# A change to a kernel

A Trainium2 kernel in Tile for eight cores. Each change is traced through the code before it is run; then its result is given, and at the end why.

## The inputs

From the reference program:

~~~python
kernel_name = 'mk_recurrent_d2_jaxref_r8_7eacc9'
~~~

The reference program's inputs, by name, type and shape, before any split over the cores:

~~~text
L0_attn_x: bfloat16 [4, 512, 128]
L0_attn_Wq: bfloat16 [128, 128]
L0_attn_Wk: bfloat16 [128, 128]
L0_attn_Wv: bfloat16 [128, 128]
L0_attn_Wo: bfloat16 [128, 128]
L0_attn_bo: bfloat16 [128]
L0_attn_wk_comp: bfloat16 [16]
L0_attn_wv_comp: bfloat16 [16]
L0_attn_pe: bfloat16 [16, 128]
L0_attn_Wg: bfloat16 [128, 3]
L0_attn_bg: bfloat16 [3]
L0_ffn_W1: bfloat16 [8, 128, 512]
L0_ffn_b1: bfloat16 [8, 512]
L0_ffn_W2: bfloat16 [8, 512, 128]
L0_ffn_b2: bfloat16 [8, 128]
L0_ffn_Wr: bfloat16 [128, 8]
L0_ffn_br: bfloat16 [8]
L1_attn_ln_w: bfloat16 [128]
L1_attn_ln_b: bfloat16 [128]
L1_attn_W_qkv: bfloat16 [128, 384]
L1_attn_b_qkv: bfloat16 [384]
L1_attn_W_proj: bfloat16 [128, 128]
L1_attn_b_proj: bfloat16 [128]
L1_ffn_gate_w: bfloat16 [128, 8]
L1_ffn_gate_b: bfloat16 [8]
L1_ffn_w1: bfloat16 [8, 128, 512]
L1_ffn_b1: bfloat16 [8, 512]
L1_ffn_w2: bfloat16 [8, 512, 128]
L1_ffn_b2: bfloat16 [8, 128]
~~~

## The kernel

This version passes the check below. Parts that the changes do not touch are left out, as marked.

~~~python
import contextlib
import functools
import ml_dtypes
import numpy as np
import concourse.bass as bass
import concourse.tile as tile
from concourse import mybir
from concourse.libnrt import (
    PhysicalAddress,
    get_dma_mask_from_physical,
    logical_to_physical_core_id,
)
F32 = mybir.dt.float32
BF = mybir.dt.bfloat16
U32 = mybir.dt.uint32
AF = mybir.ActivationFunctionType
ALU = mybir.AluOpType
AX = mybir.AxisListType
BIG = 1.0e30
SCALE = float(1.0 / np.sqrt(8.0))
EPS = 1e-5
GROUPS = [list(range(8))]
ACT_SET = 6
def input_shard_spec():
    return {"L0_attn_x": (("core_a", "core_b"), None, None)}
def _bf(a):
    return np.ascontiguousarray(a.astype(ml_dtypes.bfloat16))
@functools.cache
def _tables():
# ... lines 30 to 33 left out
    for half in range(2):
        pos = np.concatenate([(1 - half) * 256 + np.arange(256), half * 256 + np.arange(256)])
        ang = pos[:, None].astype(np.float32) * inv[None, :]
        C, S = np.cos(ang), np.sin(ang)
        cs.append(np.concatenate([C.T[f_of_d], S.T[f_of_d]], axis=1))
        r = np.arange(32)[:, None]
        mk = np.zeros((32, 8, 96), np.float32)
        kk = np.arange(64)[None, :]
        n = np.arange(32)[None, :]
        for j in range(8):
            ok = (kk <= r + 32) & (kk > r)
# ... lines 45 to 49 left out
        mask.append(np.tile(mk.reshape(32, 768), (4, 1)))
        stab.append(half * 256 + 32 * np.arange(8)[None, :] + (d % 32)[:, None])
    ang = np.arange(512)[:, None].astype(np.float32) * inv[None, :]
    trig = np.concatenate([np.cos(ang), np.sin(ang)], axis=1).reshape(4, 128, 8).transpose(1, 0, 2)
    ident = np.eye(128, dtype=np.float32)
    rep = np.zeros((128, 128), np.float32)
    for i in range(4):
        for c in range(4):
            rep[32 * i + np.arange(32), 32 * c + np.arange(32)] = -BIG
    A = np.zeros((128, 4, 112), np.float32)
    for i in range(4):
        for j in range(4):
            A[32 * i + 3 * j + 0, j, 0:64] = 1
            A[32 * i + 3 * j + 1, j, 64:96] = 1
            A[32 * i + 3 * j + 2, j, 96:112] = 1
    c4 = np.arange(4)[None, :]
    hm = (((d % 32) // 8)[:, None] == c4).astype(np.float32)
    em = ((d % 32)[:, None] == (8 * c4 + 8) % 32).astype(np.float32)
    fm = (f_of_d[:, None] == c4).astype(np.float32)
    ind = ((d // 16)[:, None] == np.arange(8)[None, :]).astype(np.float32)
    ind16 = (d[:, None] == (d % 16)[None, :]).astype(np.float32)
    com_a = np.concatenate([ident, ind16, hm, fm, ind, trig.reshape(128, 32)], axis=1)
    com_b = np.concatenate([rep, A.reshape(128, 448)], axis=1)
    cneg = np.tile((-1e-30 * (np.arange(8) + 1))[None, :], (128, 1))
    iota8 = np.tile(np.arange(8)[None, :], (128, 1))
    kk16 = np.tile((np.arange(16) % 8)[None, :], (128, 1))
    com_f32 = np.concatenate([cneg, iota8, kk16, hm, em, ident[:, 0:8]], axis=1)
    half_f32 = np.stack([np.concatenate([com_f32, t], axis=1) for t in stab]).astype(np.float32)
    return _bf(np.stack(cs)), _bf(np.stack(mask)), half_f32, _bf(com_a), _bf(com_b)
def _ranks(arm):
    base = arm.logical - arm.logical % 8
    phys = [logical_to_physical_core_id(base + q, arm.node_id_4, trn_type="TRN2") for q in range(8)]
    return arm.logical % 8, phys
def _target(arm, rank):
    me, phys = _ranks(arm)
    pa = PhysicalAddress.from_phys(phys[rank], node_id=arm.node_id_4)
    return dict(
        pid=pa.pnc,
        routing_id=pa.rid,
        dma_engine_mask=get_dma_mask_from_physical(int(arm) % 128, phys[rank]),
    )
def kernel(tc, ins, outs):
# ... lines 92 to 103 left out
    with sb_cm as sb:
        cnt = [0]
        pools = {}
        def T(shape, dt=BF, name=None):
            cnt[0] += 1
            return sb.tile(list(shape), dt, name=f"{name or 't'}_{cnt[0]}")
        def psum(tag):
            def alloc(shape, dt=F32):
                cnt[0] += 1
                return pools[tag].tile(list(shape), dt, name=f"{tag}_{cnt[0]}", tag=tag)
            return alloc
        PS, PF, ACC = psum("ps"), psum("pf"), psum("acc")
        EP, RP, OX, FB = psum("ep"), psum("rp"), psum("ox"), psum("ff")
        def mm(o, l, r, start, stop, chk=False):
            return te.matmul(o, l, r, start=start, stop=stop, skip_group_check=not chk)
        x_in = ins["L0_attn_x"]
# ... lines 120 to 127 left out
        )
        ident = com[:, 0:128]
        ind16 = com[:, 128:256]
        hm = com[:, 256:260]
# ... lines 132 to 142 left out
        cneg, iota8, kk16 = hf[:, 0:8], hf[:, 8:16], hf[:, 16:32]
        hm32, em32, id8, spos = hf[:, 32:36], hf[:, 36:40], hf[:, 40:48], hf[:, 48:56]
        sc.dma_start(out=W3[:, 256:384], in_=ins["L0_attn_Wv"][:, :])
        W1s, W2s = [], []
# ... lines 147 to 149 left out
        def load_w(L, n1, n2):
            for hh in range(2):
                es = slice(4 * hh, 4 * hh + 4)
                nc.sync.dma_start(out=W1s[L][:, es, :], in_=ins[n1][es, :, :].rearrange("e p h -> p e h"))
            for hh in range(2):
                es = slice(4 * hh, 4 * hh + 4)
                nc.sync.dma_start(
                    out=W2s[L][:, es, :, :], in_=ins[n2][es, :, :].rearrange("e (p c) d -> p e c d", c=4)
                )
# ... lines 159 to 209 left out
        b2o = T([128, 128], BF, "b2o")
        onerow = ident[:, 0:1].to_broadcast([128, 128])
        rwp = T([128, 2, 128], BF, "rwp")
        v.memset(rwp[:], 0.0)
# ... lines 214 to 229 left out
        every = nc.dram_tensor("gathered", [1792, 128], BF)
# ... lines 231 to 236 left out
        def rsqrt(var, rows, scale=1.0, bias=EPS, sgn=-0.5, name="rs"):
            l = T([128, rows], F32, name + "l")
            bt = T([128, 1], F32, name + "b")
            v.memset(bt[:], bias)
            sc.activation(l[:], var, AF.Ln, scale=scale, bias=bt[:])
            r = T([128, rows], F32, name)
            sc.activation(r[:], l[:], AF.Exp, scale=sgn)
            return r, l
# ... lines 245 to 250 left out
        bcol = T([128, 2], F32, "bcol")
        bqm = T([128, 4], F32, "bqm")
        x1 = T([128, 2, 128], F32, "x1")
        xnT = T([128, 512], BF, "xnT")
        def l0():
# ... lines 256 to 261 left out
            rstd, _ = rsqrt(mv[:, :, 1], 4, name="rstd0")
            v.tensor_scalar(w3sp[:, :, 0], w3p[:, :, 1], -1.0, None, ALU.mult)
            v.tensor_copy(w3sp[:, :, 1], w3p[:, :, 0])
            wcx = PS([128, 2])
# ... lines 266 to 277 left out
            RT = T([128, 4, 72], BF, "RT")
# ... lines 279 to 285 left out
            for t in range(4):
                te.transpose(xTp[:, 128 * t : 128 * t + 128], xn[:, t, :], ident)
            v.tensor_copy(RT[:, :, 64:72], wblk[:, 1, :].unsqueeze(1).to_broadcast([128, 4, 8]))
            Gp = PS([128, 4, 80])
# ... lines 290 to 296 left out
            G = T([128, 8, 4, 8], BF, "G")
# ... lines 298 to 309 left out
            Up = ACC([128, 4, 32])
            mm(Up[:], W3[:, 128:256], G[:, 0:4, :, :], True, False)
            mm(Up[:], W3s[:, 128:256], G[:, 4:8, :, :], False, True)
            Uq = ACC([128, 4])
            mm(Uq[:], W3[:, 0:128], Gqs[:, 0:4], True, False)
            mm(Uq[:], W3s[:, 0:128], Gqs[:, 4:8], False, True)
            lgp = PF([128, 2, 11])
            for t in range(2):
                mm(lgp[:, t, :], xnT[:, 256 + 128 * t : 384 + 128 * t], Wgr[:], True, False)
                mm(lgp[:, t, :], onerow, rowb[:, 0:11], False, True)
            kp = PS([128, 512])
            mm(kp[:], W3[:, 128:256], xnT[:], True, True)
# ... lines 322 to 336 left out
            kcs = T([128, 48], BF, "kcs")
            v.tensor_scalar(kcs[:, 0:32], ckf[:], pecs[:], None, ALU.add)
            qsb = T([128, 1], BF, "qsb")
            v.tensor_copy(qsb[:], qsum[:])
# ... lines 341 to 353 left out
            qT = T([128, 256], BF, "qT")
            v.tensor_tensor(qT[:], q12[:, 0, :], q12[:, 1, :], ALU.add)
            qk_s = T([128, 2, 512], BF, "k12")
            pos = T([128, 2, 8], F32, "pos")
            v.scalar_tensor_tensor(
# ... lines 359 to 362 left out
                ALU.mult,
                ALU.add,
            )
            v.tensor_tensor(qk_s[:, 0, :], kps[:, 0, :], Ct, ALU.mult)
            v.tensor_tensor(qk_s[:, 1, :], kps[:, 1, :], St, ALU.mult)
            kT = T([128, 512], BF, "kT")
            v.tensor_tensor(kT[:], qk_s[:, 0, :], qk_s[:, 1, :], ALU.add)
            kall = T([128, 8, 112], BF, "kall")
            hT = T([128, 8, 4, 256], BF, "hT0")
# ... lines 372 to 377 left out
            for i in range(2):
                idx = g.value_load(ix8[0:1, i : i + 1], min_val=0, max_val=31)
                cols.append((idx * 16 + (1 - half) * 256) % 512)
            g.tensor_scalar(qbd[:, :, 3, :], qv, hm32[:, 3:4], None, ALU.mult)
            for i in range(2):
                g.tensor_copy(
# ... lines 384 to 402 left out
            g.memset(wpad[:], 0.0)
            def ups(*chunks, on="A", pool=None):
                for ch in chunks:
                    e, c2 = divmod(ch, 2)
                    hp = (pool or PF)([128, 2, 256])
                    fold = ch < 8
                    for k in range(2):
                        c = 2 * c2 + k
                        if fold:
                            mm(
                                hp[:, k, :], b1v[:, :, c], ident[:, e : e + 1].to_broadcast([128, 256]),
                                True, False,
                            )
                        mm(hp[:, k, :], w1v[:, e, :, c], xnT[:, 256:512], not fold, True)
# ... lines 417 to 420 left out
                    for k in range(2):
                        bias = b1f[:, e, 2 * c2 + k : 2 * c2 + k + 1]
                        if on == "A":
                            sc.activation(ho[:, k, :], hp[:, k, :], AF.Relu, bias=bias)
                        else:
                            v.tensor_scalar(ho[:, k, :], hp[:, k, :], bias, 0.0, ALU.add, ALU.max)
            sc.activation(kall[:, :, 64:96], kcs[:, 0:32].unsqueeze(1).to_broadcast([128, 8, 32]), AF.Copy)
            ups(0, 1)
            for c in range(1, 3):
                sc.activation(qbd[:, :, c, :], qv, AF.Copy, scale=hm32[:, c : c + 1])
            v.tensor_tensor(
                msk2[:, :, 96:112],
# ... lines 433 to 437 left out
            v.tensor_copy(kall[:, :, 32:64], kT[:, 256:512].rearrange("p (j k) -> p j k", j=8))
            v.tensor_scalar(qbd[:, :, 0, :], qv, hm32[:, 0:1], None, ALU.mult)
            def down(t, eh, pool):
                yp = pool([128, 4, 128])
# ... lines 442 to 458 left out
            def vproj0(hh):
                vp = ACC([64, 4, 128])
                for k in range(4):
                    j = 4 * hh + k
                    mm(vp[:, k, :], xnT[:, 224 + 32 * j : 288 + 32 * j], W3[:, 256:384], True, True)
                sc.activation(
                    Vw[:, 4 * hh : 4 * hh + 4, :, 0:8],
                    vp[:].rearrange("p j (h d) -> p j h d", h=16),
                    AF.Copy,
                )
# ... lines 469 to 471 left out
            def rows(t):
                rps[t] = [PS([128, 4, 112]) for _ in range(4)]
                for i, P in enumerate(G4):
                    mm(rps[t][i][:], rep[P, :], msk2[P, 4 * t : 4 * t + 4, :], True, False)
                for k in range(4):
                    j = 4 * t + k
                    for i, P in enumerate(G4):
                        mm(
                            rps[t][i][:, k, :],
                            qbd[P, j].rearrange("p c q -> p (c q)"),
                            kall[P, j, :],
                            False,
                            k == 3,
                        )
            def rmax(t, i):
                v.tensor_reduce(
                    R4[t][:, i, :, :],
                    rps[t][i][:].rearrange("p j (s k) -> p j s k", k=16),
                    AX.X,
                    ALU.max,
                )
            def mneg(t):
                R = R4[t]
# ... lines 495 to 506 left out
            def ntr(t):
                nTp = ACC([128, 128], BF)
                te.transpose(nTp[:], negm0[t][:].rearrange("p i r -> p (i r)"), ident)
                return nTp
            def ncopy(nTp):
                nT = T([128, 128], BF, "nT")
                v.tensor_copy(nT[:], nTp[:])
                return nT
            def l0_sc(t, nT):
                tps = [PS([112, 4, 128]) for _ in range(4)]
                for k in range(4):
                    j = 4 * t + k
                    for i, P in enumerate(G4):
                        mm(tps[i][:, k, :], Aseg[P, k, :], nT[P, :], k == 0, False)
                    for i, P in enumerate(G4):
                        mm(tps[i][:, k, :], msk2[P, j, :], rep[P, :], False, False)
                    for i, P in enumerate(G4):
                        mm(
                            tps[i][:, k, :],
                            kall[P, j, :],
                            qbd[P, j].rearrange("p c q -> p (c q)"),
                            False,
                            k == 3,
                        )
                return tps
            def l0_exp(t, tps):
                PT = T([112, 4, 4, 4, 32], BF, "PT")
                for i in range(4):
                    sc.activation(
                        PT[:, i, :, :, :].rearrange("p c j q -> p j c q"),
                        tps[i][:].rearrange("p j (c q) -> p j c q", c=4),
                        AF.Exp,
                        scale=SCALE,
                    )
                return PT
# ... lines 542 to 571 left out
            def l0_norm(t, ow, ocs):
                den = T([128, 3, 16], F32, "den")
                ocv = ocs[:].rearrange("p h (s k) -> p s h k", s=2)
                v.tensor_scalar(den[:, 0:2, :], ocv[:, :, :, 8], 1e-30, None, ALU.max)
                v.tensor_scalar(den[:, 2, :], ow[:, :, 8], 1e-30, None, ALU.max)
                v.reciprocal(den[:], den[:])
                v.tensor_tensor(
# ... lines 579 to 591 left out
            def l0_add(o3):
                o01 = T([128, 128], BF, "o01")
                fl = o3[:].rearrange("p s h d -> p s (h d)")
                v.tensor_tensor(o01[:], fl[:, 0], fl[:, 1], ALU.add)
                v.tensor_tensor(o01[:], o01[:], fl[:, 2], ALU.add)
                return o01
            def l0_proj(t, o01):
                oTp = PS([128, 128], BF)
                te.transpose(oTp[:], o01[:], ident)
                v.tensor_copy(oT[:, 128 * t : 128 * t + 128], oTp[:])
                s0 = PS([128, 128])
                mm(s0[:], onerow, rowb[:, 16:144], True, False)
                mm(s0[:], oT[:, 128 * t : 128 * t + 128], Wo[:], False, True)
                return s0
            ups(2, pool=ACC)
            sr = T([128, 2, 8], F32, "sr")
            v.tensor_tensor(sr[:], lgs[:, :, 3:11], cneg.unsqueeze(1).to_broadcast([128, 2, 8]), ALU.max)
# ... lines 609 to 619 left out
            v.tensor_tensor(rmask[:], sr[:], m8[:, :, 1:2].to_broadcast([128, 2, 8]), ALU.is_ge)
            rows(0)
            for i in range(4):
                rmax(0, i)
            rex = T([128, 2, 8], F32, "rex")
            sc.activation(rex[:], rd[:], AF.Exp)
            gex = T([128, 2, 3], F32, "gex")
            sc.activation(gex[:], glg[:], AF.Exp)
            vcp = ACC([128, 128])
            mm(vcp[:], xcs[:], W3[:, 256:384], True, False)
            mm(vcp[:], wvp[:], pe[:], False, True)
            sc.activation(Vcs[64:96, :, 0:8], vcp[64:96, :].rearrange("p (h d) -> p h d", h=16), AF.Copy)
            sc.activation(Vcs[96:112, :, 9:17], vcp[96:112, :].rearrange("p (h d) -> p h d", h=16), AF.Copy)
            vproj0(0)
            vproj0(1)
            ups(3, 4, 5)
            mneg(0)
            v.tensor_tensor(rex[:], rex[:], rmask[:], ALU.mult)
            gsm = T([128, 2], F32, "gsm")
            v.reduce_sum(gsm[:], gex[:], axis=AX.X)
            rows(1)
            nTp0 = ntr(0)
            rmax(1, 0)
            nT0 = ncopy(nTp0)
            for i in range(1, 4):
                rmax(1, i)
            ups(6, 7, 8, 9, 10)
            mneg(1)
            rsum = T([128, 2], F32, "rsum")
            v.reduce_sum(rsum[:], rex[:], axis=AX.X)
            v.reciprocal(gsm[:], gsm[:])
            v.reciprocal(rsum[:], rsum[:])
            gat = T([128, 2, 3], F32, "gat")
            v.tensor_tensor(gat[:], gex[:], gsm[:].unsqueeze(2).to_broadcast([128, 2, 3]), ALU.mult)
            v.tensor_tensor(
                rwp[:, :, 0:8], rex[:], rsum[:].unsqueeze(2).to_broadcast([128, 2, 8]), ALU.mult
            )
            down(0, 0, ACC)
            ups(11)
            tps0 = l0_sc(0, nT0)
            nTp1 = ntr(1)
            PT0 = l0_exp(0, tps0)
            rwTp = ACC([128, 256], BF)
            for t in range(2):
                te.transpose(rwTp[:, 128 * t : 128 * t + 128], rwp[:, t, :], ident)
            nT1 = ncopy(nTp1)
            rwT = T([128, 256], BF, "rwT")
            v.tensor_copy(rwT[:], rwTp[:])
            ups(14, 15, on="D")
            ups(12, 13)
            tps1 = l0_sc(1, nT1)
            PT1 = l0_exp(1, tps1)
            oo0 = l0_pv(0, PT0)
            o3_0 = l0_norm(0, *oo0)
            down(1, 0, PF)
            o01_0 = l0_add(o3_0)
            down(0, 1, PF)
            oo1 = l0_pv(1, PT1)
            o3_1 = l0_norm(1, *oo1)
            down(1, 1, PF)
            s0_0 = l0_proj(0, o01_0)
            o01_1 = l0_add(o3_1)
            lnw32 = T([128, 1], F32, "lnw32")
            g.tensor_copy(lnw32[:], lnwb[:, 0:1])
            g.tensor_scalar(Wl[:], Wqkv[:], lnw32[:], None, ALU.mult)
            y0 = ACC([128, 2, 128])
            for t in range(2):
                mm(y0[:, t, :], rwT[:, 128 * t : 128 * t + 128], b2pad[:], t == 0, False)
            for e4 in range(2):
                for t in range(2):
                    for e in range(4 * e4, 4 * e4 + 4):
                        mm(y0[:, t, :], ident, ys0[:, t, e, :], False, e == 7)
            e1 = T([128, 2, 128], F32, "g0e")
            yc = T([128, 2, 128], F32, "g0y")
            v.tensor_scalar(yc[:], y0[:], -40.0, None, ALU.max)
            sc.activation(e1[:], yc[:], AF.Exp, scale=-1.0)
            sc.activation(e1[:], e1[:], AF.Ln, bias=1.0)
            sc.activation(e1[:], e1[:], AF.Exp, scale=-1.0)
            s0_1 = l0_proj(1, o01_1)
            bcp = PF([128, 2])
            for k in range(2):
                mm(bcp[:, k : k + 1], Wqkv[:, 128 * k : 128 * k + 128], lnwb[:, 1:2], True, True)
            bvp = PF([1, 128])
            mm(bvp[:], lnwb[:, 1:2], Wqkv[:, 256:384], True, True)
            v.tensor_tensor(bcol[:], bcp[:], bqk[:], ALU.add)
            v.tensor_scalar(bqm[:], hm32, bcol[:, 0:1], None, ALU.mult)
            v.tensor_tensor(rowb[0:1, 272:400], bvp[:], bv[:], ALU.add)
            g0 = T([128, 2, 128], F32, "g0g")
            v.tensor_tensor(g0[:], e1[:], y0[:], ALU.mult)
            for t, s0 in ((0, s0_0), (1, s0_1)):
                tmp = T([128, 128], F32, "tmp")
                v.tensor_tensor(tmp[:], g0[:, t, :], s0[:], ALU.mult)
                v.tensor_tensor(x1[:, t, :], tmp[:], xo[:, t, :], ALU.add)
        def l1():
            mv1 = T([128, 2, 2], F32, "mv1")
            for t in range(2):
                st6 = T([128, 6], F32, "st6b")
                v.bn_stats(st6[:], x1[:, t, :])
                v.bn_aggr(mv1[:, t, :], st6[:])
            rs, lrs = rsqrt(mv1[:, :, 1], 2, scale=1.0 + EPS, bias=EPS * EPS, name="rs1")
            rstd1, _ = rsqrt(mv1[:, :, 1], 2, name="rstd1")
            irs = T([128, 2], F32, "irs")
            sc.activation(irs[:], lrs[:], AF.Exp, scale=0.5)
            ir2 = T([128, 2], F32, "ir2")
            v.tensor_tensor(ir2[:], irs[:], rstd1[:], ALU.mult)
            zn = T([128, 2, 128], BF, "zn")
            z = T([128, 2, 128], F32, "z")
            for t in range(2):
                v.tensor_scalar(zn[:, t, :], x1[:, t, :], mv1[:, t, 0:1], rs[:, t : t + 1], ALU.subtract, ALU.mult)
            zTp = RP([128, 256], BF)
            for t in range(2):
                te.transpose(zTp[:, 128 * t : 128 * t + 128], zn[:, t, :], ident)
            zT = T([128, 256], BF, "zT")
            v.tensor_copy(zT[:], zTp[:])
            for t in range(2):
                g.tensor_scalar(z[:, t, :], x1[:, t, :], mv1[:, t, 0:1], rstd1[:, t : t + 1], ALU.subtract, ALU.mult)
            for arm in tc.SwitchCoreId([mybir.EngineType.Pool], n=256):
                me, _ = _ranks(arm)
                cc.remote_dma(zoth[:], zT[:], remote_sem=cc.sems[0], **_target(arm, me ^ 1))
                cc.wait_inc(cc.sems[0], 16, acquire=[zoth[:]])
            lp = RP([128, 2, 8])
            for t in range(2):
                mm(lp[:, t, :], zT[:, 128 * t : 128 * t + 128], gw[:], True, True)
            qp1 = FB([128, 256])
            mm(qp1[:], Wl[:, 0:128], zT[:], True, True)
            qb1 = T([128, 4, 256], BF, "qb1")
            def qmask(c):
                sc.activation(
                    qb1[:, c, :], qp1[:], AF.Identity, bias=bqm[:, c : c + 1], scale=hm32[:, c : c + 1]
                )
            k1 = T([128, 512], BF, "k1")
            k1x = T([128, 4, 512], BF, "k1x")
            def kproj(src, o):
                kp_ = (RP if o else EP)([128, 256])
                mm(kp_[:], Wl[:, 128:256], src, True, True)
                sc.activation(k1[:, 256 * o : 256 * o + 256], kp_[:], AF.Identity, bias=bcol[:, 1:2])
                ks = slice(256 * o, 256 * o + 256)
                for c in range(4):
                    g.tensor_scalar(
                        k1x[:, c, ks], k1[:, ks], hm32[:, c : c + 1], em32[:, c : c + 1], ALU.mult, ALU.add
                    )
            def vproj(src, o):
                vp_ = EP([128, 2, 128])
                for t in range(2):
                    mm(vp_[:, t, :], src[:, 128 * t : 128 * t + 128], Wl[:, 256:384], True, False)
                    mm(vp_[:, t, :], onerow, rowb[:, 272:400], False, True)
                return vp_
            def vproj_ev(vp_, o):
                sc.activation(
                    V1[:, 2 * o : 2 * o + 2, :, 0:8], vp_[:].rearrange("p t (h d) -> p t h d", h=16), AF.Copy
                )
            lg = T([128, 2, 8], F32, "lg")
            for t in range(2):
                v.scalar_tensor_tensor(lg[:, t, :], lp[:, t, :], ir2[:, t : t + 1], gb[:], ALU.mult, ALU.add)
            n8 = T([128, 2, 8], F32, "n8")
            i8 = T([128, 2, 8], U32, "i8")
            for t in range(2):
                v.max(n8[:, t, :], lg[:, t, :])
                v.max_index(i8[:, t, :], n8[:, t, :], lg[:, t, :])
            ld = T([128, 2, 8], F32, "ld")
            v.tensor_tensor(ld[:], lg[:], n8[:, :, 0:1].to_broadcast([128, 2, 8]), ALU.subtract)
            qmask(0)
            kproj(zT[:], 0)
            lex = T([128, 2, 8], F32, "lex")
            sc.activation(lex[:], ld[:], AF.Exp)
            d2 = T([128, 2], F32, "d2")
            v.tensor_tensor(d2[:], n8[:, :, 1], n8[:, :, 0], ALU.subtract)
            p2 = T([128, 2], F32, "p2")
            sc.activation(p2[:], d2[:], AF.Exp)
            lsum = T([128, 2], F32, "lsum")
            v.reduce_sum(lsum[:], lex[:], axis=AX.X)
            v.reciprocal(lsum[:], lsum[:])
            i2f = T([128, 2, 2], F32, "i2f")
            v.tensor_copy(i2f[:], i8[:, :, 0:2])
            dif = T([128, 2], F32, "dif")
            v.scalar_tensor_tensor(dif[:], p2[:], 0.0, i2f[:, :, 1], ALU.is_gt, ALU.mult)
            v.tensor_tensor(dif[:], dif[:], i2f[:, :, 0], ALU.max)
            v.tensor_tensor(lsum[:], lsum[:], ir2[:], ALU.mult)
            oh = wpad[:, :, 32:40]
            v.tensor_tensor(
                oh,
                iota8.unsqueeze(1).to_broadcast([128, 2, 8]),
                dif[:].unsqueeze(2).to_broadcast([128, 2, 8]),
                ALU.is_equal,
            )
            v.tensor_tensor(lex[:], lex[:], lsum[:].unsqueeze(2).to_broadcast([128, 2, 8]), ALU.mult)
            v.tensor_tensor(wpad[:, :, 0:8], lex[:], oh, ALU.mult)
            vproj_ev(vproj(zT[:], 0), 0)
            ox = OX([128, 512])
            for _ in range(4):
                mm(ox[:], ident, xnT[:], True, True)
            qmask(1)
            qmask(2)
            kproj(zoth[:], 1)
            vp1 = vproj(zoth[:], 1)
            wTp = RP([128, 256], BF)
            for t in range(2):
                te.transpose(wTp[:, 128 * t : 128 * t + 128], wpad[:, t, :], ident)
            wT = T([128, 256], BF, "wT")
            sc.activation(wT[:], wTp[:], AF.Copy)
            vproj_ev(vp1, 1)
            qmask(3)
            trq = ox[:, 288:416]
            os_ = [ox[:, 144 * t : 144 * t + 144].rearrange("p (h k) -> p h k", h=16) for t in range(2)]
            res = T([128, 2, 128], BF, "res")
            w1, w2 = W1s[1], W2s[1]
            w1v1 = w1[:].rearrange("p e (q c) -> p e q c", c=4)
            b1ov = b1o[:].rearrange("p (q c) -> p q c", c=4)
            hT1 = T([128, 4, 256], BF, "hT1")
            ys = T([128, 2, 8, 128], BF, "ys")
            us = [(t, c) for t in range(2) for c in range(4)]
            rps, qxs, PTs1, hps, ysr = {}, {}, {}, {}, {}
            def R(u, i):
                t, c = us[u]
                P = slice(32 * i, 32 * i + 32)
                rps[u, i] = RP([128, 512])[:]
                mm(rps[u, i], qb1[P, c, 128 * t : 128 * t + 128], k1[P, :], True, True)
            def r(u, i):
                t, c = us[u]
                row = (8 * c + 8) % 32
                with nc.allow_low_precision(reason="softmax shift"):
                    v.tensor_reduce(negm1[:, t, c, i, row : row + 1], rps[u, i], AX.X, ALU.max, negate=True)
            def TR(u):
                t, c = us[u]
                mm(trq, negm1[:, t, c].rearrange("p i r -> p (i r)"), ident, True, True)
            def QX(u):
                t, c = us[u]
                qx = T([128, 128], BF, "qx")
                v.tensor_tensor(qx[:], trq, qb1[:, c, 128 * t : 128 * t + 128], ALU.add)
                qxs[u] = qx
            def E(u, k):
                t, c = us[u]
                if k == 0:
                    PTs1[u] = T([128, 4, 4, 128], BF, "PT1")
                PT, qx = PTs1[u], qxs[u]
                for i in (2 * k, 2 * k + 1):
                    tp = EP([128, 512])
                    P = slice(32 * i, 32 * i + 32)
                    for kt in range(4):
                        ks = slice(128 * kt, 128 * kt + 128)
                        mm(tp[:, ks], k1x[P, c, ks], qx[P, :], kt == 0, kt == 3)
                    sc.activation(
                        PT[:, i, :, :], tp[:].rearrange("p (a q) -> p a q", a=4), AF.Exp, scale=SCALE
                    )
            def V(u, i0=0, i1=4):
                t, c = us[u]
                for i in range(i0, i1):
                    h = 4 * i + c
                    for kt in range(4):
                        mm(os_[t][:, h, :], PTs1[u][:, i, kt, :], V1[:, kt, h, :], kt == 0, kt == 3)
            def up(n):
                c2, k, part = n // 4, (n // 2) % 2, n % 2
                c = 2 * c2 + k
                if n % 4 == 0:
                    hps[0] = FB([128, 2, 256])
                hp = hps[0]
                for e in range(4 * part, 4 * part + 4):
                    mm(hp[:, k, :], w1v1[:, e, :, c], xe1[:, e, :], e == 0 and k == 0, False)
                if part:
                    mm(hp[:, k, :], b1ov[:, :, c], wT[:], False, True)
                if n % 4 == 3:
                    sc.activation(hT1[:, 2 * c2 : 2 * c2 + 2, :], hp[:], AF.Relu)
            def down(n):
                t, e, part = (n // 2) % 2, 4 * (n // 4), n % 2
                if part == 0:
                    ysr[0] = FB([128, 4, 128])
                yp = ysr[0]
                for c in range(2 * part, 2 * part + 2):
                    mm(yp[:], hT1[:, c, 128 * t : 128 * t + 128], w2[:, e : e + 4, c, :], c == 0, c == 3)
                if part:
                    yr = T([128, 4, 128], BF, "ysr")
                    sc.activation(yr[:], yp[:], AF.Copy)
                    g.tensor_tensor(
                        ys[:, t, e : e + 4, :],
                        yr[:],
                        oh[:, t, e : e + 4].unsqueeze(2).to_broadcast([128, 4, 128]),
                        ALU.mult,
                    )
            def ysum(y1, part):
                if part == 0:
                    for t in range(2):
                        mm(y1[:, t, :], wT[:, 128 * t : 128 * t + 128], b2o[:], t == 0, False)
                for t in range(2):
                    for e in range(4 * part, 4 * part + 4):
                        mm(y1[:, t, :], ident, ys[:, t, e, :], False, e == 7)
            def out_norm(t):
                o = os_[t]
                rc = T([128, 16], F32, "rc")
                v.reciprocal(rc[:], o[:, :, 8])
                on = T([128, 128], BF, "on")
                v.tensor_tensor(
                    on[:].rearrange("p (h d) -> p h d", h=16),
                    o[:, :, 0:8],
                    rc[:].unsqueeze(2).to_broadcast([128, 16, 8]),
                    ALU.mult,
                )
                return on
            def out_proj(t, on):
                sp = RP([128, 128])
                mm(sp[:], onerow, rowb[:, 144:272], True, False)
                oTp = RP([128, 128], BF)
                te.transpose(oTp[:], on[:], ident)
                oT1 = T([128, 128], BF, "oT1")
                v.tensor_copy(oT1[:], oTp[:])
                mm(sp[:], oT1[:], Wp[:], False, True)
                return sp
            def send():
                for arm in tc.SwitchCoreId([mybir.EngineType.Pool], n=256):
                    me, phys = _ranks(arm)
                    if me != 0:
                        dst = every[256 * (me - 1) : 256 * me, :].rearrange("(t p) d -> p t d", p=128)
                        cc.remote_dma(dst, res[:], remote_sem=cc.sems[1], **_target(arm, 0))
                    else:
                        n_in = sum(
                            get_dma_mask_from_physical(phys[q], phys[0]).bit_count() for q in range(1, 8)
                        )
                        cc.wait_inc(cc.sems[1], n_in, acquire=[every[:, :]])
            xe1 = T([128, 8, 256], BF, "xe1")
            wb = T([128, 8, 256], BF, "wb")
            def bcast(e0, n, bp_):
                for k in range(n):
                    e = e0 + k
                    mm(bp_[:, k, :], ident[:, e : e + 1].to_broadcast([128, 128]), wT[:], True, True)
                sc.activation(wb[:, e0 : e0 + n, :], bp_, AF.Copy)
            def xmul(e, n, eng):
                eng.tensor_tensor(
                    xe1[:, e : e + n, :],
                    wb[:, e : e + n, :],
                    zT[:].unsqueeze(1).to_broadcast([128, n, 256]),
                    ALU.mult,
                )
            R(0, 0)
            R(0, 1)
            R(0, 2)
            r(0, 0)
            r(0, 1)
            bcast(0, 2, EP([128, 2, 256])[:])
            bcast(2, 2, EP([128, 2, 256])[:])
            R(0, 3)
            r(0, 2)
            r(0, 3)
            bcast(4, 2, EP([128, 2, 256])[:])
            bcast(6, 2, FB([128, 2, 256])[:])
            R(1, 0)
            mm(ox[:], ident, xnT[:], True, True)
            xmul(0, 2, v)
            xmul(2, 2, g)
            e1 = T([128, 2, 128], F32, "g1e")
            yc = T([128, 2, 128], F32, "g1y")
            g1 = T([128, 2, 128], F32, "g1g")
            ups = [functools.partial(up, n) for n in range(8)]
            dns = [functools.partial(down, n) for n in range(8)]
            F = {2: ups[3:6], 3: ups[6:8], 4: dns[0:2], 5: dns[2:4], 6: dns[4:6], 7: dns[6:8]}
            TR(0)
            R(1, 1)
            QX(0)
            xmul(4, 2, v)
            xmul(6, 2, g)
            R(1, 2)
            E(0, 0)
            ups[0]()
            r(1, 0)
            r(1, 1)
            R(1, 3)
            E(0, 1)
            R(2, 0)
            ups[1]()
            r(1, 2)
            R(2, 1)
            r(1, 3)
            ups[2]()
            for u in range(2, 8):
                fs = list(F.get(u, ()))
                TR(u - 1)
                r(u, 0)
                QX(u - 1)
                fs[0]()
                R(u, 2)
                R(u, 3)
                E(u - 1, 0)
                r(u, 1)
                r(u, 2)
                V(u - 2)
                fs[1]()
                if u < 7:
                    R(u + 1, 0)
                    R(u + 1, 1)
                r(u, 3)
                E(u - 1, 1)
                if len(fs) > 2:
                    fs[2]()
            TR(7)
            QX(7)
            on0 = out_norm(0)
            y1 = FB([128, 2, 128])
            ysum(y1, 0)
            E(7, 0)
            V(6)
            E(7, 1)
            sp0 = out_proj(0, on0)
            w0 = T([128, 128], F32, "w0")
            v.tensor_tensor(w0[:], z[:, 0, :], sp0[:], ALU.add)
            ysum(y1, 1)
            v.tensor_scalar(yc[:], y1[:], -40.0, None, ALU.max)
            sc.activation(e1[:], yc[:], AF.Exp, scale=-1.0)
            sc.activation(e1[:], e1[:], AF.Ln, bias=1.0)
            sc.activation(e1[:], e1[:], AF.Exp, scale=-1.0)
            V(7)
            on1 = out_norm(1)
            sp1 = out_proj(1, on1)
            v.tensor_tensor(g1[:], e1[:], y1[:], ALU.mult)
            g.tensor_tensor(w0[:], w0[:], g1[:, 0, :], ALU.mult)
            g.tensor_tensor(res[:, 0, :], w0[:], x1[:, 0, :], ALU.add)
            s1 = T([128, 128], F32, "s1")
            v.tensor_tensor(s1[:], z[:, 1, :], sp1[:], ALU.add)
            v.tensor_tensor(s1[:], s1[:], g1[:, 1, :], ALU.mult)
            v.tensor_tensor(res[:, 1, :], s1[:], x1[:, 1, :], ALU.add)
            send()
            return res
        E3 = {mybir.EngineType.PE, mybir.EngineType.Activation, mybir.EngineType.DVE}
        def scoped(spec, body, engines):
            with contextlib.ExitStack() as st:
                for tag, bufs in spec:
                    pools[tag] = st.enter_context(tc.psum_pool(name=tag, bufs=bufs))
                with tc.manual_schedule(engines=engines):
                    return body()
        scoped((("ps", 4), ("pf", 2), ("acc", 2)), l0, E3 | {mybir.EngineType.Pool})
        res = scoped((("ep", 3), ("rp", 3), ("ox", 1), ("ff", 1)), l1, E3)
        cc_cm.__exit__(None, None, None)
        of = out[:, :, :].rearrange("b s d -> (b s) d")
        with tc.If(pid == 0):
            nc.sync.dma_start(out=of[256:2048, :], in_=every[:, :])
        sc.dma_start(out=of[0:256, :].rearrange("(t p) d -> p t d", p=128), in_=res[:])
~~~

## The check

Each version is built for the chip and then run in the instruction-level simulator with its race detector on. The run must end, and the outputs must be finite and agree with the reference within bounds. A version can fail by a data race, a semaphore race, a deadlock, NaN or inf, wrong values, a read of memory that it has not written, or a refusal by the build. The simulator fills memory that was never written with NaN and refuses most reads of bytes that still belong to an earlier tile. Tile gives a tile its slot at its first write; tiles of one tag take their slots in the order in which the code first writes them, while other ready work may be reordered; a deadlock over slots is found when the kernel is built.

## Change 1, to the kernel above

~~~diff
--- before.py
+++ after.py
@@ -817,8 +817,7 @@
                 te.transpose(wTp[:, 128 * t : 128 * t + 128], wpad[:, t, :], ident)
             wT = T([128, 256], BF, "wT")
             sc.activation(wT[:], wTp[:], AF.Copy)
-            vproj_ev(vp1, 1)
-            qmask(3)
+            v.tensor_scalar(qb1[:, 3, :], qp1[:], hm32[:, 3:4], bqm[:, 3:4], ALU.mult, ALU.add)
             trq = ox[:, 288:416]
             os_ = [ox[:, 144 * t : 144 * t + 144].rearrange("p (h k) -> p h k", h=16) for t in range(2)]
             res = T([128, 2, 128], BF, "res")
@@ -895,13 +894,20 @@
                         oh[:, t, e : e + 4].unsqueeze(2).to_broadcast([128, 4, 128]),
                         ALU.mult,
                     )
+                    if n < 6:
+                        g.tensor_tensor(
+                            ys[:, t, e : e + 2, :], ys[:, t, e : e + 2, :], ys[:, t, e + 2 : e + 4, :], ALU.add
+                        )
+                        g.tensor_tensor(ys[:, t, e, :], ys[:, t, e, :], ys[:, t, e + 1, :], ALU.add)
             def ysum(y1, part):
                 if part == 0:
                     for t in range(2):
                         mm(y1[:, t, :], wT[:, 128 * t : 128 * t + 128], b2o[:], t == 0, False)
-                for t in range(2):
-                    for e in range(4 * part, 4 * part + 4):
-                        mm(y1[:, t, :], ident, ys[:, t, e, :], False, e == 7)
+                    terms = [(0, 0), (1, 0), (0, 4)]
+                else:
+                    terms = [(1, e) for e in range(4, 8)]
+                for t, e in terms:
+                    mm(y1[:, t, :], ident, ys[:, t, e, :], False, e == (4, 7)[t])
             def out_norm(t):
                 o = os_[t]
                 rc = T([128, 16], F32, "rc")
@@ -950,10 +956,11 @@
                 )
             R(0, 0)
             R(0, 1)
-            R(0, 2)
             r(0, 0)
             r(0, 1)
             bcast(0, 2, EP([128, 2, 256])[:])
+            vproj_ev(vp1, 1)
+            R(0, 2)
             bcast(2, 2, EP([128, 2, 256])[:])
             R(0, 3)
             r(0, 2)
@@ -969,7 +976,15 @@
             g1 = T([128, 2, 128], F32, "g1g")
             ups = [functools.partial(up, n) for n in range(8)]
             dns = [functools.partial(down, n) for n in range(8)]
-            F = {2: ups[3:6], 3: ups[6:8], 4: dns[0:2], 5: dns[2:4], 6: dns[4:6], 7: dns[6:8]}
+            none = lambda: None
+            F = {
+                2: (ups[2], ups[3], none),
+                3: (ups[4], ups[5], ups[6]),
+                4: (ups[7], dns[0], dns[1]),
+                5: (none, dns[2], dns[3]),
+                6: (none, dns[4], dns[5]),
+                7: (none, dns[6], none),
+            }
             TR(0)
             R(1, 1)
             QX(0)
@@ -982,17 +997,20 @@
             r(1, 1)
             R(1, 3)
             E(0, 1)
-            R(2, 0)
             ups[1]()
             r(1, 2)
+            R(2, 0)
             R(2, 1)
             r(1, 3)
-            ups[2]()
             for u in range(2, 8):
-                fs = list(F.get(u, ()))
+                fs = F[u]
                 TR(u - 1)
-                r(u, 0)
-                QX(u - 1)
+                if u == 2:
+                    QX(u - 1)
+                    r(u, 0)
+                else:
+                    r(u, 0)
+                    QX(u - 1)
                 fs[0]()
                 R(u, 2)
                 R(u, 3)
@@ -1004,22 +1022,23 @@
                 if u < 7:
                     R(u + 1, 0)
                     R(u + 1, 1)
+                else:
+                    dns[7]()
                 r(u, 3)
                 E(u - 1, 1)
-                if len(fs) > 2:
-                    fs[2]()
+                fs[2]()
             TR(7)
             QX(7)
             on0 = out_norm(0)
+            E(7, 0)
             y1 = FB([128, 2, 128])
             ysum(y1, 0)
-            E(7, 0)
+            E(7, 1)
             V(6)
-            E(7, 1)
+            ysum(y1, 1)
             sp0 = out_proj(0, on0)
             w0 = T([128, 128], F32, "w0")
             v.tensor_tensor(w0[:], z[:, 0, :], sp0[:], ALU.add)
-            ysum(y1, 1)
             v.tensor_scalar(yc[:], y1[:], -40.0, None, ALU.max)
             sc.activation(e1[:], yc[:], AF.Exp, scale=-1.0)
             sc.activation(e1[:], e1[:], AF.Ln, bias=1.0)
@@ -1027,7 +1046,8 @@
             V(7)
             on1 = out_norm(1)
             sp1 = out_proj(1, on1)
-            v.tensor_tensor(g1[:], e1[:], y1[:], ALU.mult)
+            for t in range(2):
+                v.tensor_tensor(g1[:, t, :], e1[:, t, :], y1[:, t, :], ALU.mult)
             g.tensor_tensor(w0[:], w0[:], g1[:, 0, :], ALU.mult)
             g.tensor_tensor(res[:, 0, :], w0[:], x1[:, 0, :], ALU.add)
             s1 = T([128, 128], F32, "s1")
~~~

### Trace

1. The hunks, in order.
 - Hunk 1: `vproj_ev(vp1, 1)` leaves its place, and `qmask(3)` becomes a VectorE `tensor_scalar` from `qp1` (tag `ff`, PSUM) to `qb1[:, 3, :]`.
 - Hunk 2: GpSimd folds four expert slices of `ys` into one for n < 6, and `ysum` takes the folded terms.
 - Hunk 3: `R(0, 2)` moves after `bcast(0, ...)`, and `vproj_ev(vp1, 1)` lands there (tags `ep`, `rp`).
 - Hunk 4: `F` becomes triples with `none`.
 - Hunk 5: `R(2, 0)` moves later, `ups[2]` goes into the loop, and QX and r swap at u = 2.
 - Hunk 6: `dns[7]` runs at u = 7 in the else branch; `fs[2]()` is unconditional.
 - The tail: `E(7, 0)` and `E(7, 1)` move ahead, `ysum(y1, 1)` goes before `out_proj(0, on0)`, and `g1` is multiplied per t.

2. The new `tensor_scalar`. `qmask` computes Identity with `bias=bqm[:, c : c + 1], scale=hm32[:, c : c + 1]`, that is qp1*hm32 + bqm. The new line computes (qp1 mult hm32) add bqm, the same value. `bqm` is F32 and written in `l0`; `hm32` is a slice of `hf`, also used as a pointer scalar on `qv`. The Trainium skill's VectorE page requires two pointer scalars to share a dtype; `bqm` is declared F32 and `hf` holds the table named f32. The one PSUM tensor input is legal, and the output is a bf16 SBUF tile. ScalarE reads the same bank in `qmask(1)` and `qmask(2)`; the accesses are in one tracked tile, so same-bank pairs of two engines get ordered.

3. Does `qp1` still free its `ff` slot? The next `FB` is `bcast(6, 2, FB(...))`, with one buffer. Its write waits on qmask 0 to 2 on ScalarE and on the `tensor_scalar` on VectorE, which sits before `r(0, 0)` and needs `qp1`, `bqm` and `hm32`. Neither needs a later PE instruction, so no cycle forms.

4. Tag `ep`, three slots. First writes: kproj(0) s0, vproj(0) s1, `vp1` s2, bcast(0) s0, bcast(2) s1, bcast(4) s0. bcast(4) needs the bcast(0) copy, which stands before `vproj_ev(vp1, 1)` on ScalarE. ScalarE order is now: copy `wT`, bcast(0) copy, `vproj_ev(vp1, 1)`, bcast(2) copy, bcast(4) copy. The bcast(0) copy waits on bcast(0) matmuls, which need only s0 (freed by the kproj(0) activation) and `wT`. So that copy and the evacuation come ahead of PE's need. `V1` is first read by `V(0)` at u = 2, well after.

5. Tag `rp`, three slots: zTp s0, lp s1, kproj(1) s2, wTp s0, R(0,0) s1, R(0,1) s2, R(0,2) s0, R(0,3) s1, R(1,0) s2. R(0,2) needs the `wT` copy; it is now after bcast(0), which needs `wT` as well. R(0,3) needs r(0,0), R(1,0) needs r(0,1), R(1,1) needs r(0,2), R(1,2) needs r(0,3). VectorE reaches these before `QX(0)`, except that `xmul(0, 2, v)` comes between and needs only `wb` from bcast(0). Then R(1,3) needs r(1,0), R(2,0) needs r(1,1), R(2,1) needs r(1,2). Those follow QX(0), whose TR(0) is ahead on PE. No wait runs backwards.

6. Can the loop deadlock? u = 2: PE runs TR(1), ups[2], R(2,2), R(2,3). R(2,2) needs r(1,3), before the loop on VectorE. R(2,3) needs r(2,0), now after QX(1); QX(1) needs TR(1), already ahead on PE, and TR(1) needs r(1,0..3), which are earlier. Closed. Middle trip u = 4: TR(3) needs r(3,3); r(4,0) reads R(4,0), written in trip 3; R(4,3) needs r(4,0); R(5,0) needs r(4,1) and R(5,1) needs r(4,2), both before them on VectorE and dependent on R(4,1) and R(4,2). Last trip u = 7: no further R, `dns[7]` instead, then r(7,3) and E(6,1). TR rewrites `trq` only after QX of the former unit, by tracked write-after-read.

7. Tag `ff` through the loop. ups 0 and 1 run before it; u = 2 gives ups 2 and 3, whose n = 3 Relu frees the tile; u = 3 gives ups 4, 5, 6 with a new tile at n = 4; u = 4 gives ups 7, then dns 0, 1; u = 5 dns 2, 3; u = 6 dns 4, 5; u = 7 dns 6, 7. Every n runs exactly once and in order. At u = 4 the Relu of ups 7 stands on ScalarE before E(3,0), and dns 0 comes on PE after E(3,0) and V(2). `hT1` is complete by then. `y1` is first written after dns 7, whose Copy precedes E(6,1) on ScalarE.

8. Are the folded sums right? `down` n = 1 is t 0, e 0; n = 3 is t 1, e 0; n = 5 is t 0, e 4; n = 7 is t 1, e 4. The first add does slots e, e+1 += e+2, e+3; the second e += e+1. So part 0 takes (0,0), (1,0), (0,4), all folded, and part 1 takes (1,4) to (1,7), unfolded, as n = 7 skips the fold. All sixteen terms are counted once. `oh` is a one-hot mask by `ALU.is_equal`, so bf16 rounding of the sums adds next to nothing.

9. Are those GpSimd adds safe? All operands are SBUF; the output equals in0 exactly in address, and in1 is disjoint. Tile's dependencies cover the product and the two adds against each other, and the matmul reads of `ys`. The printed adds of the same kind into bf16 (`o01`) are accepted without `allow_low_precision`.

10. Accumulation flags in `y1`. The t = 0 `b2o` matmul starts and clears the bank's bits; the t = 1 one then overwrites clear columns; later terms add. The stop at (0,4) and (1,7) has no effect on data. E(7,1) and V(6) write other banks in between.

11. The tail. `out_norm(0)` reads `ox` after V(0) to V(3), and V(6) waits on it by bank tracking. PE: E(7,0), ysum 0, E(7,1), V(6), ysum 1, out_proj(0). VectorE: rc, on, oT1 copy, w0, then `yc`. The oT1 copy needs out_proj's transpose, behind ysum 1, which waits on GpSimd's product of dns 7, fed by ScalarE's Copy ahead of E(6,1). GpSimd owes nothing to VectorE there. V(7) needs E(7,1), earlier. `rp` tail: sp0, oTp, sp1, oTp; the last reuses the first oTp's slot, freed by the oT1 copy, before out_proj(1)'s copy. The two `g1` halves cover all elements before `w0` and `s1` use them.

12. Weighing. No fault was found. The riskiest new access is likely the `ep` slot chain of `vp1`, released by `vproj_ev(vp1, 1)` standing between bcast(0) and bcast(2) on ScalarE. Next is the fold against `ysum`, closed by `terms` matching n < 6. The forecast is a pass.

Verdict before the run: it passes the check (chance of passing: 90 in 100).

### Result

The version passed the check.

## Why change 1 passed

A near version deadlocked:

~~~text
concourse.bass_interp.DeadlockException: Deadlock detected!
Tile ff_230_1692 (needed by I-1693, InstMatmult from kernel.py::118) is waiting for a slot of tag 'ff' of pool 'ff' (bufs=1); all of that tag's slots are held by ff_197_1590.
If the tiles on a line above must be live at the same time, raise bufs= for their tag or give some of them another tag.
Core 0, ins I-1694, InstMatmult from kernel.py::118 deadlocked waiting for instruction I-1693, InstMatmult from kernel.py::118 to start in instruction I-1694
Core 0, ins I-1695, InstActivation from kernel.py::948 deadlocked waiting for instruction I-1693, InstMatmult from kernel.py::118 to complete in instruction I-1695
[cut]
~~~

From that version to this one:

~~~diff
--- before.py
+++ after.py
@@ -818,4 +818,5 @@
             wT = T([128, 256], BF, "wT")
             sc.activation(wT[:], wTp[:], AF.Copy)
+            v.tensor_scalar(qb1[:, 3, :], qp1[:], hm32[:, 3:4], bqm[:, 3:4], ALU.mult, ALU.add)
             trq = ox[:, 288:416]
             os_ = [ox[:, 144 * t : 144 * t + 144].rearrange("p (h k) -> p h k", h=16) for t in range(2)]
@@ -997,5 +998,4 @@
             R(1, 3)
             E(0, 1)
-            qmask(3)
             ups[1]()
             r(1, 2)
~~~

The place most easily broken is the single slot of tag `ff`. `qp1` holds it until the last of four reads. The next `ff` tile is the one in `bcast(6, 2, FB([128, 2, 256])[:])`, whose matmuls cannot start before that read is done.

The change makes the fourth read `v.tensor_scalar(qb1[:, 3, :], qp1[:], hm32[:, 3:4], bqm[:, 3:4], ALU.mult, ALU.add)`, written ahead of `R(0, 0)` and of every `bcast`. Its inputs are ready without that later tile, so `qp1` can be released. The value is the same as `qmask(3)` gives.

In the near version that line is absent and `qmask(3)` stands after `E(0, 1)`. ScalarE is under `tc.manual_schedule(engines=engines)` with `E3`. There the copy in `bcast(6, ...)` comes before `qmask(3)`; the copy needs the matmuls, and the matmuls need the slot that `qmask(3)` would free.

The message shows `ff_230_1692` waiting on `ff_197_1590`, then activation I-1695 waiting on matmul I-1693. It names no source tile, but by the line numbers of the diffs line 948 of the near version is the `sc.activation` in `bcast`. The only `bcast` on tag `ff` is `bcast(6, ...)`, and the one `ff` tile written before it is `qp1`, so these are the `bcast` tile, `qp1` and the `bcast` copy. The rule comes from the message and the code: with `("ff", 1)`, the last reader of one tile must not stand, in its engine's order, behind work that needs the next tile.

The trace in hindsight. The forecast was right. Step 3 decided it: the one `ff` buffer, the next `FB` in `bcast(6, 2, FB(...))`, and a last reader "before `r(0, 0)`". Step 7 carries the same tag through the loop and tail.



Step 12 put the `vp1` chain first. The near version's deadlock shows the `ff` chain of step 3 was a break actually met nearby. Step 9 leans partly on the passing `o01` adds for the build's acceptance of bf16 sums; the pass settles that for the simulator build. The pass also settles, under the check's bounds, the folded `ys` sums of step 8 and that the slot waits of steps 4 to 6 and 11 close no cycle. A run on a chip: not run.

To carry over. When a read of a tile from a one-buffer tag is moved or given to another engine under a manual schedule, check that the tile's last reader does not stand, in its engine's order, behind an instruction that depends on the tag's next tile.
